# A change to a kernel

A Trainium2 kernel in raw Bass. Each change is traced through the code before it is run; then its result is given, and at the end why.

## The inputs

From the reference program:

~~~python
kernel_name = 'mk_decoder_postln_d2_seqx_r8_df1e29'
~~~

The reference program's inputs, by name, type and shape:

~~~text
x: float32 [1, 1024, 128]
ctx_1024: float32 [1, 6404, 128]
mask_BxS2_ik0: int32 [1, 6404]
L0_attn_W_qkv: float32 [384, 128]
L0_attn_W_out: float32 [128, 128]
L0_xattn_Wq: float32 [128, 128]
L0_xattn_bq: float32 [128]
L0_xattn_Wk: float32 [128, 128]
L0_xattn_bk: float32 [128]
L0_xattn_Wv: float32 [128, 128]
L0_xattn_bv: float32 [128]
L0_xattn_Wo: float32 [128, 128]
L0_xattn_bo: float32 [128]
L0_ffn_Wqkv: float32 [6, 128, 3072]
L0_ffn_q_scale: float32 [6, 64]
L0_ffn_k_scale: float32 [6, 64]
L0_ffn_Wo: float32 [6, 1024, 128]
L0_ffn_ln_g: float32 [6, 128]
L0_ffn_ln_b: float32 [6, 128]
L0_ffn_W1: float32 [6, 128, 682]
L0_ffn_b1: float32 [6, 682]
L0_ffn_W2: float32 [6, 341, 128]
L0_ffn_b2: float32 [6, 128]
L1_attn_qkv_w: float32 [384, 128]
L1_attn_q_norm_w: float32 [8]
L1_attn_q_norm_b: float32 [8]
L1_attn_k_norm_w: float32 [8]
L1_attn_k_norm_b: float32 [8]
L1_attn_proj_w: float32 [128, 128]
L1_attn_proj_b: float32 [128]
L1_xattn_Wq: float32 [128, 1024]
L1_xattn_Wk: float32 [128, 1024]
L1_xattn_Wv: float32 [128, 1024]
L1_xattn_Wo: float32 [1024, 128]
L1_xattn_bo: float32 [128]
L1_ffn_w_gate: float32 [384, 128]
L1_ffn_w_up: float32 [384, 128]
L1_ffn_w_down: float32 [128, 384]
~~~

## The kernel

This version passes the check below. Parts that the changes do not touch are left out, as marked.

~~~python
from contextlib import ExitStack
import numpy as np
import concourse.bass as bass
from concourse import mybir
F32 = mybir.dt.float32
F32R = mybir.dt.float32r
BF16 = mybir.dt.bfloat16
ALU = mybir.AluOpType
ACT = mybir.ActivationFunctionType
AX = mybir.AxisListType
P = 128
T = 1024
# ... lines 13 to 264 left out
def masked_attention_stage(nc, A, g):
    NCH = A["mask_rows"].shape[0]
# ... lines 267 to 317 left out
def small_attention_stage(nc, A, g, name, q_src, k_src=None, v_src=None, count=None, chunk=None):
# ... lines 319 to 340 left out
    opening = [("Q", 0, n, h) for n in range(G) for h in range(2)]
# ... lines 342 to 351 left out
    splits = [u for u in opening if u[0] in "QK"]
# ... lines 353 to 358 left out
    order = [u for units in turn_units for u in units]
    place = {u: n for n, u in enumerate(order)}
    NU = len(order)
# ... lines 362 to 388 left out
        def seen(self, u, before=0):
# ... lines 390 to 398 left out
    with ExitStack() as ctx:
# ... lines 400 to 438 left out
        S = {n: s.sem(n) for n in names}
# ... lines 440 to 473 left out
        def _(pe):
            pe.wait_ge(S["loaded"], N_LOADED)
            pe.wait_ge(S["set_up"], 2)
            def body(at_, ahead, steps, units):
                def unit(u):
# ... lines 479 to 482 left out
                    if kind == "Q":
# ... lines 484 to 529 left out
                def scores(i, off):
# ... lines 531 to 542 left out
                for (i, off), here in zip(steps, units):
                    if at_.has(off):
                        scores(i, off)
# ... lines 546 to 563 left out
        def _(act):
            act.wait_ge(S["loaded"], N_LOADED)
            act.sem_inc(S["acc_free"], 1)
            def body(at_, ahead, steps, units):
                def upper(u):
# ... lines 569 to 576 left out
                    which = 0 if kind == "Q" else 1
# ... lines 578 to 589 left out
                for u in ahead:
                    if u[0] in "QK":
                        upper(u)
                for (i, off), here in zip(steps, units):
# ... lines 594 to 637 left out
        def _(dve):
# ... lines 639 to 646 left out
            def body(at_, ahead, steps, units):
# ... lines 648 to 669 left out
                def unit(u):
                    kind, later, n, *arg = u
                    got = ring[:, at_.slot(u), :]
                    if kind == "Q":
                        h = arg[0]
                        dve.wait_ge(S["hi_done"], at_.splits_done(u))
                        ins = dve.scalar_tensor_tensor(out=q_m[:, n, cols(h)], in0=got, scalar=bias[:, 0, 0, n:n + 1],
                                                       in1=hi[:, at_.split(u) % 2, :], op0=ALU.add, op1=ALU.subtract)
                    elif kind == "K":
                        dve.wait_ge(S["hi_done"], at_.splits_done(u))
                        ins = dve.scalar_tensor_tensor(out=k_s[:, n, :], in0=got, scalar=bias[:, 1, 0, n:n + 1],
                                                       in1=hi[:, at_.split(u) % 2, :], op0=ALU.add, op1=ALU.subtract)
                    else:
                        dve.wait_ge(S["ring_ps"], at_.seen(u))
                    if kind == "V":
                        ins = dve.tensor_tensor(
                            v[:, 2 * n:2 * n + 2, :, 0:E],
                            got[:, 0:2 * D].rearrange("p (t h e) -> p t h e", t=2, e=E),
                            bias_v[:].rearrange("p (h e) -> p h e", e=E).unsqueeze(1).to_broadcast([P, 2, G * R, E]),
                            ALU.add)
                    elif kind == "M":
                        t, r = arg
                        ins = dve.tensor_reduce(top[:, n % 2, t, r:r + 1], got, AX.X, ALU.max)
                    elif kind == "T":
                        h = arg[0]
                        ins = dve.tensor_tensor(q_s[:, n % 2, cols(h)], q_m[:, n, cols(h)], got, ALU.add)
                    elif kind == "O":
                        h = arg[0]
                        dve.wait_ge(S["factor_done"], at_.count(G, G * later + n + 1))
                        if n or later or not isinstance(at_.a, int) or at_.a:
                            dve.wait_ge(S["o_sum"],
                                        at_.count(4 * G, 4 * G * later + 2 * (2 * (n - 1) + h) + 2 + O_BASE))
                        src = got.rearrange("p (t r c) -> p t r c", t=NT, c=W)[:, :, :, 0:E + 1]
                        new = factor[:, n % 2, 1, NT * h:NT * h + NT, :].unsqueeze(3).to_broadcast([P, NT, R, E + 1])
                        ins = dve.tensor_tensor(o_new[:, h, :, :, :], src, new, ALU.mult)
                    ins.then_inc(S["ring_free"], 1)
                for u in ahead:
                    if count and u == ("K", 0, 0):
                        masked(32)
                    unit(u)
                    if u[0] == "M" and u[2] == 1 and tuple(u[3:]) in MAXIMA[:4]:
                        lowest(MAXIMA.index(tuple(u[3:])), 0, 0)
                for (i, off), here in zip(steps, units):
                    n, k = divmod(i, 16)
                    if count and i == 12:
                        masked(at_.count(32, 64))
                    next_n = (group(n + 1)[0] + off, group(n + 1)[1])
                    stages = [2 * (k - AHEAD), 2 * (k - AHEAD) + 1] if k in (AHEAD, AHEAD + 1) and at_.has(next_n[0]) else []
                    for u in here:
                        unit(u)
                        if stages:
                            lowest(stages.pop(0), *next_n)
                    for stage in stages:
                        lowest(stage, *next_n)
            total = run(dve, body)
            dve.wait_ge(S["o_sum"], total * (4 * G) + O_BASE)
            dve.reciprocal(inv[:], o[:, :, :, E]).then_inc(S["inv_done"], 1)
            dve.wait_ge(S["inv_done"], 1)
            dve.tensor_tensor(att[:].rearrange("p t (h e) -> p t h e", e=E), o[:, :, :, 0:E],
                              inv[:].unsqueeze(3).to_broadcast([P, NTOK, G * R, E]), ALU.mult)\
               .then_inc(S["att_done"], 1)
            dve.wait_ge(S["y_ps"], 1)
            dve.scalar_tensor_tensor(out=y[:], in0=flat(2), scalar=bias_o[:, 0:1], in1=g.xT[:], op0=ALU.add,
                                     op1=ALU.add).then_inc(S["y_done"], 1)
            norm.vector(dve)
def cross_attention_stage(nc, A, g):
    N, HEADS = KEYS, LHEADS
    chunks = [(c, min(BANK, N - c)) for c in range(0, N, BANK)]
    tiles = [(c, min(P, N - c)) for c in range(0, N, P)]
    NCH, NT, PER = len(chunks), len(tiles), BANK // P
    OWN = NCH - 2
    TAIL = N - OWN * BANK
    def key_at(e, lo):
        return lo if lo < OWN * BANK else lo + e * TAIL
    order = [*range(OWN, NCH), *range(OWN)]
    triples = [range(j, min(j + 3, NT)) for j in range(0, NT, 3)]
    NJ = len(triples)
    groups = [range(PER * c, PER * c + PER) for c in range(NT // PER)]
    groups += [range(PER * len(groups), NT - 1), range(NT - 1, NT)]
    NV, V_EARLY = len(groups), len(groups) - 3
    N_SUM = NT - 2
    RING = 9
    class Part:
        def __init__(self, sums, fills, ends, values):
            steps = [[[], [], []] for _ in range(NJ if sums else NCH + 3)]
            pre, mid, post = range(3)
            keys_at = dict(zip(order, (0, 1, 2, 3, 4, 5, 7, 8, 9, 11, 12, 13, 15)))
            if ends:
                steps[3 if sums else 1][post] += [("U", 0, 0)]
            if fills and sums:
                steps[0][pre] += [("Q", 0, 0)]
                for c, j in keys_at.items():
                    steps[j][pre] += [("K", c, 0)]
                    places = ((j, post), (j + 1, mid)) if c == order[-1] else ((j + 1, mid), (j + 1, post))
                    for n, (at_step, k) in enumerate(places):
                        steps[at_step][k] += [("M", c, 2 * n + m) for m in range(2)]
                steps[NJ - 1][post] += [("T", 0, 0)]
            if ends:
                steps[7 if sums else 4][post] += [("Y", 0, 0)]
            if fills and sums:
                where = {item: (j, k) for j, step in enumerate(steps) for k, items in enumerate(step) for item in items}
                for n, c in enumerate(order):
                    assert where["K", c, 0] < where["M", c, 0]
                    assert n + 3 >= NCH or where["M", c, NTOK // 2 - 1] < where["K", order[n + 3], 0]
            elif fills:
                steps[0][pre] += [("Q", 0, 0)]
                for n, c in enumerate(order):
                    steps[n + 1][pre] += [("K", c, 0)]
                    steps[n + 2][mid] += [("M", c, m) for m in range(NTOK // 2)]
                steps[NCH + 2][mid] += [("T", 0, 0)]
            for v in values:
                if not sums:
                    at_step = min(v + 3, NCH + 1)
                else:
                    at_step = (PER * v + PER - 1) // 3 + 2 if v < V_EARLY else (6, 10, 11)[v - V_EARLY]
                steps[at_step][pre] += [("V", v, 0)]
            self.sums, self.fills, self.ends, self.values = sums, fills, ends, values
            self.place, self.freed, self.copied = {}, [], []
            self.steps = []
            for step in steps:
                out = []
                for items in step:
                    out.append([(len(self.place) + n, *item) for n, item in enumerate(items)])
                    for item in items:
                        self.place[item] = len(self.freed)
                        self.freed.append(item[0] != "V")
                self.steps.append(out)
            self.kinds = [item[0] for item in self.place]
            self.n = len(self.kinds)
            self.n_freed = sum(self.freed)
            self.n_copied = self.n - self.n_freed
    early, late = range(V_EARLY), range(V_EARLY, NV)
    first = Part(False, True, False, range(NV))
    head_0 = Part(True, True, False, ())
    odd = Part(True, True, True, early)
    even = Part(True, True, True, late)
    head_15 = Part(True, False, True, ())
    ending = Part(False, False, True, ())
    LOOPS = (HEADS - 2) // 2
    loop_n, loop_freed = odd.n + even.n, odd.n_freed + even.n_freed
    assert loop_n % 2 == 0
    with ExitStack() as ctx:
        s = Scope(nc, ctx, "xat")
        ctxT = s.sb("ctxT", [P, N])
        w_qk = s.sb("w_qk", [P, 2, 2 * P])
        w_v = s.sb("w_v", [P, P])
        w_o = s.sb("w_o", [P, 2, D])
        bias_o = s.sb("bias_o", [P, 1])
        k_hl = s.sb("k_hl", [P, N + TAIL], F32R)
        k_h1 = s.sb("k_h1", [P, N + TAIL], F32R)
        k_up = s.sb("k_up", [P, 3, BANK], F32R)
        v = s.sb("v", [P, NT, P])
        q_hh = s.sb("q_hh", [P, 2, T], F32R)
        q_lm = s.sb("q_lm", [P, 2, T], F32R)
        p_full = s.sb("p_full", [P, RING, T])
        part = s.sb("part", [P, NTOK, NCH])
        top = s.sb("top", [P, NTOK])
        ones = s.sb("ones", [P, GROUP])
        p_sum = s.sb("p_sum", [P, 2, T])
        inv = s.sb("inv", [P, BANK])
        o_raw = s.sb("o_raw", [P, BANK])
        o = s.sb("o", [P, BANK])
        y = s.sb("y", [P, T])
        sc = s.ps("sc", [P, 3, BANK])
        acc = s.ps("acc", [P, BANK])
        ring = s.ps("ring", [P, 2, 2, BANK])
        names = ("consts", "set_up", "pool_set", "w_even", "w_odd", "wv_loaded", "wo_even", "wo_odd", "ctx_loaded", "ring_ps",
                 "ring_free", "hi_done", "up_done", "copy_done", "v_done", "top_done", "s_ps", "exp_done", "sum_done",
                 "fold_done", "pv_done", "acc_free", "inv_done", "o_done", "y_sum")
        S = {n: s.sem(n) for n in names}
# ... lines 840 to 890 left out
        def _(sp):
            sp.dma_start(w_qk[:, 0, :], A["L1_xattn_wqk"][0]).then_inc(S["w_even"], 16)
            for n, c in enumerate(order):
# ... lines 894 to 914 left out
                fetch(w_o[:, 1, :], "L1_xattn_wo2", i * 2 + 3, S["wo_odd"])
        @block.tensor
        def _(pe):
            def body(at_):
                part, e = at_.part, at_.e
                prev, nxt = 1 - e, 1 - e
                def item(l, kind, c, t):
                    slot, last_in = place_of(at_, l), before(part, l)
                    if last_in >= 0 and not part.freed[last_in]:
                        pe.wait_ge(S["v_done"], at_.filled_through(last_in))
                    elif last_in >= 0 or part is not first:
                        pe.wait_ge(S["ring_free"], at_.free_through(last_in))
                        if last_in >= 0 and part.kinds[last_in] == "K":
                            upper = sum(k in "QK" for k in part.kinds[:last_in + 1])
                            pe.wait_ge(S["hi_done"], at_.heads(NCH + 1, NCH + 1 + upper))
                    if kind == "Q":
                        pe.wait_ge(S["w_odd" if nxt else "w_even"], at(at_.i, 16, 16 * ((at_.head + 1) // 2 + 1)))
                        for h in range(2):
                            last = pe.matmul(slot[:, h, :], w_qk[:, nxt, 0:P], g.xT[:, cols(h)], start=True, stop=True)
                    elif kind == "K":
                        lo, width = chunks[c]
                        if part is first:
                            pe.wait_ge(S["ctx_loaded"], 16 * (order.index(c) + 1))
                        last = pe.matmul(slot[:, 0, 0:width], w_qk[:, nxt, P:2 * P], ctxT[:, lo:lo + width],
                                         start=True, stop=True)
                    elif kind == "V":
                        if c == 0:
                            pe.wait_ge(S["wv_loaded"], at(at_.i, 16, 16 if part is first else 32))
                        if part is first:
                            pe.wait_ge(S["ctx_loaded"], 16 * (order.index(min(c, NCH - 1)) + 1))
                        for m, tile in enumerate(groups[c]):
                            lo, size = tiles[tile]
                            last = pe.matmul(slot[0:size, 0, m * P:(m + 1) * P], ctxT[:, lo:lo + size], w_v[:],
                                             start=True, stop=True, skip_group_check=True)
                    elif kind == "M":
                        lo, width = chunks[c]
                        lo = key_at(nxt, lo)
                        n = order.index(c)
                        if t == 0:
                            pe.wait_ge(S["hi_done"], at_.heads(NCH + 1, NCH + 1 + n + 2))
                        pe.matmul(slot[:, 0, 0:width], q_hh[0:GROUP, nxt, 2 * t * P:(2 * t + 1) * P],
                                  k_hl[0:GROUP, lo:lo + width], start=True, stop=True)
                        last = pe.matmul(slot[:, 1, 0:width], q_hh[GROUP:P, nxt, (2 * t + 1) * P:(2 * t + 2) * P],
                                         k_up[GROUP:P, n % 3, 0:width], start=True, stop=True)
                    elif kind == "T":
                        pe.wait_ge(S["top_done"], at_.heads(1, 2))
                        for m in range(NTOK):
                            last = pe.matmul(slot[:, m // 4, m % 4 * P:(m % 4 + 1) * P],
                                             top[:, m:m + 1].to_broadcast([P, P]), g.ident[:],
                                             start=True, stop=True, skip_group_check=True)
                    elif kind == "U":
                        pe.wait_ge(S["fold_done"], at_.heads(1, 0))
                        for h in range(2):
                            last = pe.matmul(slot[h * GROUP:(h + 1) * GROUP, 0, :], ones[:], p_sum[:, prev, cols(h)],
                                             start=True, stop=True, skip_group_check=True)
                    elif kind == "Y":
                        pe.wait_ge(S["wo_odd" if prev else "wo_even"], at(at_.i, 16, 16 * ((at_.head - 1) // 2 + 1)))
                        pe.wait_ge(S["o_done"], at_.heads(1, 1))
                        for h in range(2):
                            half = slice(h * GROUP, (h + 1) * GROUP)
                            last = pe.matmul(slot[:, h, :], w_o[half, prev, :], o[half, :], start=True, stop=True)
                    last.then_inc(S["ring_ps"], 1)
                def weigh(t, e, before):
                    lo, size = tiles[t]
                    pe.wait_ge(S["exp_done"], at_.heads(2 * NT, 2 * (before + t + 1)))
                    for h in range(2):
                        last = pe.matmul(acc[h * GROUP:(h + 1) * GROUP, :], v[0:size, t, e * GROUP:(e + 1) * GROUP],
                                         p_full[0:size, at_.buffer(t), cols(h)], start=(t == 0),
                                         stop=(t == NT - 1), skip_group_check=True)
                    last.then_inc(S["pv_done"], 1)
                def score(n):
                    j, h = divmod(n, 2)
                    lo, size = tiles[j]
                    lo = key_at(e, lo)
                    if n >= 3 or part is not head_0:
                        pe.wait_ge(S["exp_done"], at_.heads(2 * NT, n - 2))
                    to = sc[0:size, n % 3, :]
                    pe.matmul(to, k_hl[:, lo:lo + size], q_hh[:, e, cols(h)], start=True, stop=False)
                    pe.matmul(to, k_h1[:, lo:lo + size], q_lm[:, e, cols(h)], start=False, stop=True)\
                      .then_inc(S["s_ps"], 1)
# ... lines 995 to 1001 stand in the diff
                        pe.wait_ge(S["ring_free"], at_.free(0))
                        if part is head_0:
                            pe.wait_ge(S["v_done"], NV)
                            pe.wait_ge(S["set_up"], 2)
# ... lines 1006 to 1012 stand in the diff
                    for it in mid:
                        item(*it)
                    if j == 0 and part.ends:
                        for t in triples[-1]:
                            weigh(t, prev, -NT)
                    if part.sums and j >= 1:
                        if j == 1:
                            if at_.head:
                                pe.wait_ge(S["acc_free"], at_.heads(1, 0))
                            pe.wait_ge(S["v_done"], at(at_.i, NV, NV if at_.head <= 1 else NV + V_EARLY)
                                       if part is not head_15 else (LOOPS + 1) * NV)
                        if part is even and groups[V_EARLY][0] in triples[j - 1]:
                            pe.wait_ge(S["v_done"], at(at_.i, NV, 2 * NV))
                        for t in triples[j - 1]:
                            weigh(t, e, 0)
                    for it in post:
                        item(*it)
            run(pe, body)
            norm.tensor(pe, c=HEADS + 1)
        @block.scalar
        def _(act):
            def body(at_):
                part, e = at_.part, at_.e
                nxt = 1 - e
                hi = 0
                def fill(l, kind, c, t):
                    nonlocal hi
                    slot = place_of(at_, l)
                    act.wait_ge(S["ring_ps"], at_.shown(l + 1))
                    if kind == "Q":
                        hi += 1
                        act.activation(q_hh[:, nxt, :].rearrange("p (a b) -> p a b", a=2), slot[:, :, :],
                                       ACT.Copy).then_inc(S["hi_done"], 1)
                    elif kind == "K":
                        hi += 1
                        lo, width = chunks[c]
                        lo = key_at(nxt, lo)
                        act.activation(k_up[GROUP:P, order.index(c) % 3, 0:width], slot[GROUP:P, 0, 0:width],
                                       ACT.Copy).then_inc(S["up_done"], 1)
                        act.activation(k_hl[0:GROUP, lo:lo + width], slot[0:GROUP, 0, 0:width], ACT.Copy)\
                           .then_inc(S["hi_done"], 1)
                        copies.append((lo, width, hi))
                    elif kind == "V":
                        if part is odd:
                            act.wait_ge(S["pv_done"], at_.heads(NT, groups[c][-1] + 1))
                        elif part is even:
                            act.wait_ge(S["pv_done"], at_.heads(NT, 0))
                        size, k = tiles[groups[c][0]][1], len(groups[c])
                        act.activation(v[0:size, groups[c][0]:groups[c][0] + k, :],
                                       slot[0:size, 0, 0:k * P].rearrange("p (t e) -> p t e", e=P), ACT.Copy)\
                           .then_inc(S["v_done"], 1)
                def buffer_free(t):
                    if t >= RING:
                        act.wait_ge(S["pv_done"], at_.heads(NT, t - RING + 1))
                        act.wait_ge(S["sum_done"], at_.heads(N_SUM, max(1, t - RING)))
                    elif part is not head_0:
                        held = NT - 1 - (NT - 1 - t) % RING
                        act.wait_ge(S["pv_done"], at_.heads(NT, held - NT + 1))
                        if held == NT - 1:
                            act.wait_ge(S["fold_done"], at_.heads(1, 0))
                        else:
                            act.wait_ge(S["sum_done"], at_.heads(N_SUM, held - N_SUM))
                def weights(n):
                    t, h = divmod(n, 2)
                    size = tiles[t][1]
                    if h == 0:
                        buffer_free(t)
                    act.wait_ge(S["s_ps"], at_.heads(2 * NT, n + 1))
                    act.activation(p_full[0:size, at_.buffer(t), cols(h)], sc[0:size, n % 3, :], ACT.Exp,
                                   scale=GROUP ** -0.5).then_inc(S["exp_done"], 1)
                for j, (pre, _, _) in enumerate(part.steps):
# ... lines 1084 to 1095 stand in the diff
                    if part.ends and j == 0:
                        act.wait_ge(S["pv_done"], at_.heads(NT, 0))
                        act.wait_ge(S["o_done"], at_.heads(1, 0))
                        act.activation(o_raw[:], acc[:], ACT.Copy).then_inc(S["acc_free"], 1)
                    for lo, width, n in copies:
                        act.wait_ge(S["hi_done"], at_.heads(NCH + 1, NCH + 1 + n))
                        act.activation(k_h1[0:GROUP, lo:lo + width], k_hl[0:GROUP, lo:lo + width], ACT.Copy)\
                           .then_inc(S["copy_done"], 1)
            run(act, body)
            norm.scalar(act)
        @block.gpsimd
        def _(pool):
            cells = ((k_h1[GROUP:P, :], 0.0), (k_h1[GROUP:GROUP + 1, :], 1.0), (q_lm[GROUP:P, :, :], 0.0))
            for n, (ap, value) in enumerate(cells):
                if n:
                    pool.wait_ge(S["pool_set"], n)
                pool.memset(ap.bitcast(F32), value).then_inc(S["pool_set"], 1)
            pool.wait_ge(S["pool_set"], len(cells))
            pool.sem_inc(S["set_up"], 1)
            def body(at_):
                if not at_.part.sums:
                    return
                e = at_.e
                for t in range(1, NT - 1):
                    pool.wait_ge(S["exp_done"], at_.heads(2 * NT, 2 * (t + 1)))
                    if t == 1:
                        pool.wait_ge(S["o_done"], at_.heads(1, 1 if at_.head == 0 else 0))
                        first_in = p_full[:, at_.buffer(0), :]
                    else:
                        pool.wait_ge(S["sum_done"], at_.heads(N_SUM, t - 1))
                        first_in = p_sum[:, e, :]
                    pool.tensor_tensor(p_sum[:, e, :], first_in, p_full[:, at_.buffer(t), :], ALU.add)\
                        .then_inc(S["sum_done"], 1)
                last = tiles[NT - 1][1]
                pool.wait_ge(S["exp_done"], at_.heads(2 * NT, 2 * NT))
                pool.wait_ge(S["sum_done"], at_.heads(N_SUM, N_SUM))
                pool.tensor_tensor(p_sum[0:last, e, :], p_sum[0:last, e, :], p_full[0:last, at_.buffer(NT - 1), :],
                                   ALU.add).then_inc(S["fold_done"], 1)
            run(pool, body)
        @block.vector
        def _(dve):
            dve.memset(ones[:], 1.0).then_inc(S["set_up"], 1)
            dve.sem_inc(S["o_done"], 1)
            dve.wait_ge(S["consts"], 16)
            dve.tensor_scalar(y[:], g.xT[:], bias_o[:, 0:1], None, ALU.add).then_inc(S["y_sum"], 1)
            def body(at_):
                part_, e = at_.part, at_.e
                prev, nxt = 1 - e, 1 - e
                hi = 0
                for step in part_.steps:
                    for l, kind, c, t in [it for items in step for it in items]:
                        if kind == "V":
                            continue
                        slot = place_of(at_, l)
                        if kind == "Q":
                            dve.wait_ge(S["hi_done"], at_.heads(NCH + 1, NCH + 2))
                        elif kind == "K":
                            hi += 1
                            dve.wait_ge(S["up_done"], at_.heads(NCH, NCH + hi))
                        else:
                            dve.wait_ge(S["ring_ps"], at_.shown(l + 1))
                        if kind == "Q":
                            pair = lambda ap: ap.rearrange("p (a b) -> p a b", a=2)
                            ins = dve.tensor_tensor(pair(q_lm[0:GROUP, nxt, :]), slot[0:GROUP, :, :],
                                                    pair(q_hh[0:GROUP, nxt, :]), ALU.subtract)
                        elif kind == "K":
                            lo, width = chunks[c]
                            key = slice(key_at(nxt, lo), key_at(nxt, lo) + width)
                            ins = dve.tensor_tensor(k_hl[GROUP:P, key], slot[GROUP:P, 0, 0:width],
                                                    k_up[GROUP:P, order.index(c) % 3, 0:width], ALU.subtract)
                        elif kind == "M":
                            ins = dve.tensor_reduce(part[:, 2 * t:2 * t + 2, c], slot[:, :, 0:chunks[c][1]], AX.X,
                                                    ALU.max)
                        elif kind == "T":
                            if part_ is first:
                                dve.wait_ge(S["set_up"], 2)
                            ins = dve.tensor_scalar(q_lm[GROUP:GROUP + 1, nxt, :].rearrange("p (a b) -> p a b", a=2),
                                                    slot[GROUP:GROUP + 1, :, :], -1.0, None, ALU.mult)
                        elif kind == "U":
                            ins = dve.reciprocal(inv[:], slot[:, 0, :])
# ... lines 1176 to 1188 left out
                        if kind == "M" and (c, t) == (order[-1], NTOK // 2 - 1):
# ... lines 1190 to 1269 left out
def local_stage(nc, A, g):
    L = A["L0_ffn_w"].shape[0]
    with ExitStack() as ctx:
# ... lines 1273 to 1319 left out
        S = {n: s.sem(n) for n in names}
# ... lines 1321 to 1418 left out
        def _(pe):
            pe.wait_ge(S["setup"], 4)
            def steps(i):
# ... lines 1422 to 1459 left out
                def scores(x):
# ... lines 1461 to 1564 left out
                def step(kind, n):
# ... lines 1566 to 1581 left out
                    elif kind == "S":
                        scores(n)
# ... lines 1584 to 1942 left out
        S = {n: s.sem(n) for n in names}
# ... lines 1944 to 2179 left out
~~~

## The check

Each version is built for the chip and then run in the instruction-level simulator with its race detector on. The run must end, and the outputs must be finite and agree with the reference within bounds. A version can fail by a data race, a semaphore race, a deadlock, NaN or inf, wrong values, a read of memory that it has not written, or a refusal by the build. The simulator fills memory that was never written with NaN and refuses most reads of bytes that still belong to an earlier tile.

## Change 1, to the kernel above

~~~diff
--- before.py
+++ after.py
@@ -995,7 +995,7 @@
                 for j, (pre, mid, post) in enumerate(part.steps):
                     scores = [2 * t + h for t in triples[j] for h in range(2)] if part.sums else []
                     for it in pre:
-                        if it[1] == "Q" or not scores:
+                        if it[1] in "QK" or not scores:
                             item(*it)
                     if part.sums and j == 0:
                         pe.wait_ge(S["copy_done"], at_.heads(NCH, NCH))
@@ -1006,7 +1006,7 @@
                     for n in scores[:3]:
                         score(n)
                     for it in pre:
-                        if it[1] != "Q" and scores:
+                        if it[1] not in "QK" and scores:
                             item(*it)
                     for n in scores[3:]:
                         score(n)
@@ -1084,12 +1084,12 @@
                     copies = []
                     scores = [2 * t + h for t in triples[j] for h in range(2)] if part.sums else []
                     for it in pre:
-                        if it[1] == "Q" and scores:
+                        if it[1] in "QK" and scores:
                             fill(*it)
                     for n in scores[:3]:
                         weights(n)
                     for it in pre:
-                        if it[1] != "Q" or not scores:
+                        if it[1] not in "QK" or not scores:
                             fill(*it)
                     for n in scores[3:]:
                         weights(n)
~~~

### Trace

1. The hunks, in order.
 - PE hunk 1: at each step of a `sums` part, `K` items join `Q` ahead of the `copy_done` wait and `scores[:3]`. It touches `ring`, `w_qk`, `ctxT`, `ring_ps`.
 - PE hunk 2: `K` leaves the group issued after `score(n)` for `scores[:3]`; only `V` stays there.
 - ACT hunk, first part: `fill` of `K` moves ahead of `weights` for `scores[:3]`. It touches `k_up`, `k_hl`, `up_done`, `hi_done`.
 - ACT hunk, second part: only `V` remains between the two groups of weights.

2. Item numbering. `steps[j][pre]` receives Q, then K, then V, so `l` still rises along both queues. ACT and PE keep the same relative order, and DVE walks all items by `l`. The counts `shown(l + 1)` and `free_through` keep their meaning. This closes.

3. Could PE and ACT block each other? At step j, PE K waits for its slot's previous item.
 - If that item is an M, DVE frees it after `ring_ps`, already issued.
 - If it is a V, ACT filled it in an earlier step, before that step's `weights(3..)`.
 - ACT's K fill waits for `ring_ps` of K, which PE now issues before the scores of step j. PE reaches it after `weigh` of triple j-2, whose weights ACT issued earlier.

 At step 0, `copy_done` at `at_.heads(NCH, NCH)` concerns copies that ACT issued at the end of earlier parts' steps. No cycle appears in the printed lines; `place_of`, `before` and `at_` are left out.

4. Step 0: `k_up` index 0 is rewritten by K n=0 of the next head. Its last PE reader is the M of n=12 in the part before (12 % 3 = 0). ACT waits for `ring_ps` of the new K, issued after that M. The Trainium skill's TensorE page says matmuls start and complete in program order, so the increment covers that M. The `k_hl` target goes through `key_at(nxt, lo)`, the region doubled by `TAIL`, whose last score readers lie in the previous part. This is safe for PE reads.

5. Are the shared columns safe? `keys_at` has 13 values, and the steps place chunks for NCH = 13, so OWN = 11 and order = 11, 12, 0, 1, ..., 10. Chunks 0 to 10 have `key_at` equal to `lo` for both heads: the next head overwrites the current head's keys. Chunk c holds tiles 4c to 4c+3; step j scores tiles 3j to 3j+2. Before step j, tiles up to 3j-1 are scored.
 - chunk 0, step 2: needs tile 3, scored through 5. Fine.
 - chunk 1, step 3: needs 7, through 8. Fine.
 - chunk 2, step 4: needs 11, through 11. Fine.
 - chunk 3, step 5: needs 15, through 14 only.
 - chunk 4, step 7: 19 against 20. Chunk 5, step 8: 23 against 23. Fine.
 - chunk 6, step 9: needs 27, through 26 only.
 - chunks 7 and 8, steps 11 and 12: 31 against 32, 35 against 35. Fine.
 - chunk 9, step 13: needs 39, through 38 only.
 - chunk 10, step 15: 43 against 44. Fine.

 In the old order `scores[:3]` at step 5 were n = 30, 31, 32, which finish tile 15 before K. That was what protected it.

6. Does some other wait order step 5? PE now runs K of chunk 3 (`last.then_inc(S["ring_ps"], 1)`), then `score(30)`, reading `k_hl[:, 1920:2048]`. Its only wait is `exp_done` at n - 2 = 28. ACT runs `act.wait_ge(S["ring_ps"], at_.shown(l + 1))`, writes `k_up`, then writes `k_hl[0:GROUP, 1536:2048]`. Nothing there waits for `s_ps` of n = 30 or 31; those waits stand in `weights(30)` and `weights(31)`, now after the fill. DVE's write `k_hl[GROUP:P, key]` waits only for `up_done`. Neither side waits for the other over columns 1920 to 2047, so the suspicion holds: ACT and DVE writes are unordered with PE's reads.

7. Does `k_h1` suffer too? The copy into `k_h1` follows all weights of the step, whose `s_ps` waits cover scores 30 and 31. It is ordered. `q_hh` and `q_lm` of `nxt` are not read by `scores` of `e`, and Q did not move.

8. Weighing. The first occurrence is in `head_0`, step 5, and it repeats in every part that has both sums and fills. The missing order exists on every schedule, so the race detector should report it before any comparison of outputs. Wrong values would follow only if the next head's keys land before the score reads them, which the fill's lag makes less certain. A hang found no support. The forecast is a data race on `k_hl`, tile 15's columns, between PE's score matmuls and the ACT and DVE fills of chunk 3.

Verdict before the run: it fails with a data race (chance of passing: 3 in 100).

### Result

The version failed with a data race.

~~~text
RaceCondition: Single-core race (core 0)
WRITE(xat_k_hl) without proper synchronization with prior op READ(xat_k_hl) which is PE instruction #8650, but this WRITE is only synchronized with PE instructions through #8647.
Prior Instruction I-13907 :  PE Matmult wait:S[xat_exp_done]>=29 out=[dt.float32@xat_sc_set+512:[[1536, 128], [1, 512]]] in=[dt.float32r@xat_q_hh_set+512:[[2048, 128], [1, 512]], dt.float32r@xat_k_hl_set+1920:[[7176, 128], [1, 128]]] start_tensor_calc=True stop_tensor_calc=False tile_size=(128, 128) tile_position=(0, 0) 
Current Instruction I-17345 : ACT Activation out=[dt.float32r@xat_k_hl_set+1536:[[7176, 64], [1, 512]]] in=[dt.float32@xat_ring_set+1024:[[2048, 64], [1, 512]], 0, 1, 0] func=ActivationFunctionType.Copy  update:S[xat_hi_done]++1
Prior Instruction Traceback:
  File
~~~

## Trying a fix

Steps 5 and 6 found this fault: PE's read of `xat_k_hl` from 1920 (tile 15, `S[xat_exp_done]>=29`) meets ACT's write from 1536, chunk 3, synchronized only through PE #8647, not #8650. Chunks 6 and 9 repeat it. ACT lacks an `s_ps` wait.

~~~diff
--- before.py
+++ after.py
@@ -1048,4 +1048,6 @@
                         lo, width = chunks[c]
                         lo = key_at(nxt, lo)
+                        if part.sums and c < OWN:
+                            act.wait_ge(S["s_ps"], at_.heads(2 * NT, 2 * PER * (c + 1)))
                         act.activation(k_up[GROUP:P, order.index(c) % 3, 0:width], slot[GROUP:P, 0, 0:width],
                                        ACT.Copy).then_inc(S["up_done"], 1)
~~~

Chunk 3 waits for 32 scores, covering tile 15; chunks 6 and 9 wait for 56 and 80. The wait precedes `k_up`, so `up_done` carries the order to DVE. Those scores lie in `scores[:3]` and need only the previous step's weights, so no cycle appears. No buffer or increment is added. The remaining risk is a second fault in left-out lines that the first one hid; a pass is likely. Chance of passing: 88 in 100.

The patched version passed the check.

The pass confirms that the `s_ps` wait orders ACT's fill and, through `up_done`, DVE's write, without a hang in the simulator. It cures the fault; the patched version was not run on a chip. PE keeps `K` ahead of the scores, but ACT's fills of chunks 3, 6 and 9 now wait for the first two scores of their own step, so that overlap is given up.

## Why change 1 failed

The deciding rule, that engines are ordered only by semaphores, is in the Trainium skill's architecture page. Before the change, the `s_ps` waits in `weights` for `scores[:3]` stood ahead of the fill on ACT, and on PE the matmul of `K` followed those scores.

A chip has the same unordered pair. ACT's FIFO puts the exponentials that `score(31)` awaits before the fill, so PE probably reads first, but nothing guarantees it; no run shows harm.

The trace in hindsight. Steps 5 and 6 decided it and hold. Step 5 assumed NCH = 13 from the 13 values of `keys_at`; the row length 7176 = N + TAIL agrees with it, with N = 6404.

The message names the read of `score(31)`, while step 6 worked through `score(30)`; both read tile 15. It settles the unordered ACT write; the DVE write that step 6 also suspected is not named. Step 3 rested on the left-out `place_of`, `before` and `at_`. The patched version keeps all hunks of the change and every step of `keys_at`, and its pass supports the finding of no hang in the simulator.

To carry over. When a fill that overwrites a buffer in place is moved ahead of the reads in its step, recount for every chunk the last tile it covers against the tiles whose reads the fill still waits for, because the move may have taken away the only ordering.
